# A change to a kernel

A Trainium2 kernel in Tile for eight cores. Each change is traced through the code before it is run; then its result is given, and at the end why.

## The inputs

From the reference program:

~~~python
kernel_name = 'mk_adj_ffn_d1_adj_r2_12a894'
_drawn_inputs = setup_float32
def setup_float32(seed: int=0):
    np.random.seed(seed)
    _w = jnp.asarray
    def _rec_inputs():
        import jax
        import jax.numpy as jnp
        _gk = jax.random.key(0)
        x = -0.0005207 + 1.001 * jax.random.normal(jax.random.fold_in(_gk, 1), (4096, 128), jnp.float32)
        _a = jax.random.bernoulli(jax.random.fold_in(_gk, 2), 0.00195312, (4096, 4096))
        _af = _a.astype(jnp.float32)
        adj = _af
        return (x, adj)
    x, adj = _rec_inputs()
    def _L0_gnn_setup():
        import jax, jax.numpy as jnp
        import numpy as np
        N, M, D = (4096, 4096, 128)
        GAMMA = 0.1
        NEG = -9000000000000000.0
        XAVIER_GAIN = 1.414
        key = jax.random.key(0)
        k1, k2, k3, k4, k5 = jax.random.split(key, 5)
        input1 = jax.random.normal(k1, (N, D), dtype=jnp.float32)
        input2 = jax.random.normal(k2, (M, D), dtype=jnp.float32)
        adj = (jax.random.uniform(k3, (N, M)) < 0.004).astype(jnp.float32)
        std = XAVIER_GAIN * float(np.sqrt(2.0 / (D + 1)))
        a1 = jax.random.normal(k4, (D, 1), dtype=jnp.float32) * std
        a2 = jax.random.normal(k5, (D, 1), dtype=jnp.float32) * std
        return {'input1': input1, 'input2': input2, 'adj': adj, 'a1': a1, 'a2': a2}
    _L0_gnn_all = _L0_gnn_setup()
    _L0_gnn_in = {k: v for k, v in _L0_gnn_all.items() if k in ('input2', 'a1', 'a2')}
    del _L0_gnn_all
    def _L0_ffn_setup():
        import jax, jax.numpy as jnp
        import numpy as np
        IN_CH = 128
        OUT_CH = 128
        key = jax.random.key(0)
        kx, kw, kb = jax.random.split(key, 3)
        x = jax.random.normal(kx, (8, 2048, IN_CH), dtype=jnp.float32)
        bound = 1.0 / np.sqrt(IN_CH)
        weight = jax.random.uniform(kw, (OUT_CH, IN_CH), dtype=jnp.float32, minval=-bound, maxval=bound)
        bias = jax.random.uniform(kb, (OUT_CH,), dtype=jnp.float32, minval=-bound, maxval=bound)
        return {'x': x, 'weight': weight, 'bias': bias}
    _L0_ffn_all = _L0_ffn_setup()
    _L0_ffn_in = {k: v for k, v in _L0_ffn_all.items() if k in ('weight', 'bias')}
    del _L0_ffn_all
    return {'x': x, 'adj': adj, 'L0_gnn_input2': _L0_gnn_in['input2'], 'L0_gnn_a1': _L0_gnn_in['a1'], 'L0_gnn_a2': _L0_gnn_in['a2'], 'L0_ffn_weight': _L0_ffn_in['weight'], 'L0_ffn_bias': _L0_ffn_in['bias']}
def setup_float32(seed=0):
    import zlib
    import numpy as np
    out = dict(_drawn_inputs(seed))
    spreads = {}
    factors = {'L0_ffn_bias': 3.466}
    for name, (base, spread) in spreads.items():
        noise = np.random.default_rng([zlib.crc32(name.encode()), seed]).standard_normal(out[name].shape)
        drawn = base * np.exp(spread * noise) if base else spread * noise
        out[name] = jnp.asarray(drawn.astype(out[name].dtype))
    for name, factor in factors.items():
        out[name] = (out[name] * factor).astype(out[name].dtype)
    return out
def setup_inputs():
    return {k: jnp.asarray(v).astype(jnp.bfloat16) for k, v in setup_float32(0).items()}
~~~

## The kernel

This version passes the check below.

~~~python
import math
import concourse.bass as bass
import concourse.tile as tile
from concourse import mybir
from concourse.masks import make_identity
BF = mybir.dt.bfloat16
F32 = mybir.dt.float32
I32 = mybir.dt.int32
ALU = mybir.AluOpType
ACT = mybir.ActivationFunctionType
AX = mybir.AxisListType
ET = mybir.EngineType
PSUM = bass.MemoryType.PSUM
N_IT = 4
N_JT = 32
LOG_SCALE = 72.0 * math.log(2.0)
LN_EPS = 1e-5
T_LIMIT = 20.0
RHO_LIMIT = 2.0 ** 25
NEG_BIG = -3.0e38
N_J1 = 24
POOL_U = range(25, 32)
HALVES = ((0, 0), (0, 1), (0, 2), (0, 3), (1, 0), (1, 1), (1, 2), (2, 0), (2, 1), (2, 2), (3, 0), (3, 1), (3, 2))
def input_shard_spec():
    return {
        "x": (("core_a", "core_b", "hbm"), None),
        "adj": (("core_a", "core_b", "hbm"), None),
    }
def kernel(tc, ins, outs):
    nc = tc.nc
    x, adj, vin = ins["x"], ins["adj"], ins["L0_gnn_input2"]
    a1, a2, wf, bias = ins["L0_gnn_a1"], ins["L0_gnn_a2"], ins["L0_ffn_weight"], ins["L0_ffn_bias"]
    out = outs[0]
    with (
        tc.tile_pool(name="const", bufs=1) as cp,
        tc.tile_pool(name="big", bufs=1) as bp,
        tc.tile_pool(name="work", bufs=2) as wp,
        tc.tile_pool(name="dram", bufs=1, space=bass.MemoryType.DRAM) as dp,
        tc.tile_pool(name="tp", bufs=3, space=PSUM) as tpp,
        tc.tile_pool(name="acc", bufs=1, space=PSUM) as accp,
        tc.tile_pool(name="misc", bufs=1, space=PSUM) as mp,
        tc.manual_schedule(engines={ET.PE, ET.DVE, ET.Activation, ET.SP, ET.Pool}),
    ):
        nc.scalar.preload_act_table_set("natural_log_exp_and_others")
        xs = cp.tile([128, N_IT, 128], BF, name="xs")
        nc.sync.dma_start(out=xs[:], in_=x[:, :].rearrange("(t p) d -> p t d", p=128))
        a1s = cp.tile([128, 1], BF, name="a1s")
        a2s = cp.tile([128, 1], BF, name="a2s")
        nc.scalar.dma_start(out=a1s[:], in_=a1[:, :])
        nc.scalar.dma_start(out=a2s[:], in_=a2[:, :])
        ws = cp.tile([128, 128], BF, name="ws")
        nc.scalar.dma_start(out=ws[:], in_=wf[:, :])
        bs = cp.tile([1, 128], BF, name="bs")
        vr = [bp.tile([128, 8, 128], BF, name=f"vr{g}") for g in range(4)]
        ar = {(it, g): bp.tile([128, 1024], BF, name=f"ar{it}_{g}") for it, g in HALVES}
        a2h = bp.tile([128, 12, 256], BF, name="a2h")
        def load_v(g):
            nc.sync.dma_start(out=vr[g][:], in_=vin[g * 1024:(g + 1) * 1024, :].rearrange("(p b) d -> p b d", b=8))
        def load_a(it, g):
            nc.sync.dma_start(out=ar[it, g][:], in_=adj[it * 128:(it + 1) * 128, g * 1024:(g + 1) * 1024])
        def load_a2():
            src = adj[128:512, 3072:4096].rearrange("(c p) (r f) -> r p c f", p=32, r=4)
            for r in range(4):
                nc.sync.dma_start(out=a2h[r * 32:(r + 1) * 32], in_=src[r])
        load_v(0)
        load_a(0, 0)
        load_v(1)
        load_v(2)
        load_v(3)
        for it, g in HALVES[1:10]:
            load_a(it, g)
        load_a2()
        for it, g in HALVES[10:]:
            load_a(it, g)
        nc.sync.dma_start(out=bs[:], in_=bias[:].rearrange("(a d) -> a d", a=1))
        warm = cp.tile([128, 128], BF, name="warm")
        nc.vector.memset(warm[:], 1.0)
        ones = cp.tile([128, 512], BF, name="ones")
        nc.vector.memset(ones[:], 1.0)
        nls = cp.tile([128, 1], F32, name="nls")
        nc.vector.memset(nls[:], -LOG_SCALE)
        epsc = cp.tile([128, 1], F32, name="epsc")
        nc.vector.memset(epsc[:], LN_EPS)
        tiny = cp.tile([128, 1], F32, name="tiny")
        nc.vector.memset(tiny[:], 1e-30)
        ident = cp.tile([128, 128], BF, name="ident")
        make_identity(nc, ident[:])
        identf = cp.tile([128, 128], F32, name="identf")
        make_identity(nc, identf[:])
        va = []
        for g in range(4):
            vg = bp.tile([128, 8, 130], BF, name=f"va{g}")
            nc.gpsimd.memset(vg[:, :, 128:130], 1.0)
            va.append(vg)
        wm = accp.tile([128, 512], F32, name="wm", tag="acc2")
        for _ in range(28):
            nc.tensor.matmul(wm[:, 0:128], lhsT=warm[:], rhs=warm[:], start=True, stop=True)
        ea = cp.tile([128, N_JT], F32, name="ea")
        eb = cp.tile([128, N_JT], F32, name="eb")
        t_all = cp.tile([128, N_JT], F32, name="t_all")
        tps = mp.tile([128, N_JT], F32, name="tps", tag="m")
        vq = [vr[g][:] for g in range(4)]
        tvs, vTs = {}, {}
        def v_trans(g):
            tvs[g] = tpp.tile([128, 1024], BF, name="tv", tag="tp")
            for b in range(8):
                nc.tensor.transpose(tvs[g][:, b * 128:(b + 1) * 128], vq[g][:, b, :], ident[:])
        def v_evac(g, on_act):
            vTs[g] = wp.tile([128, 1024], BF, name="vT")
            if on_act:
                nc.scalar.activation(vTs[g][:], tvs[g][:], ACT.Copy)
            else:
                nc.vector.tensor_copy(out=vTs[g][:], in_=tvs[g][:])
        def v_dot(g):
            for b in range(8):
                jt = g * 8 + b
                nc.tensor.matmul(tps[:, jt:jt + 1], lhsT=vTs[g][:, b * 128:(b + 1) * 128], rhs=a2s[:],
                                 start=(jt == 0), stop=(b == 7), skip_group_check=True)
        def v_exp(h):
            hs = slice(h * 16, (h + 1) * 16)
            nc.scalar.activation(ea[:, hs], tps[:, hs], ACT.Exp, bias=nls[:])
            nc.scalar.activation(eb[:, hs], tps[:, hs], ACT.Exp, bias=nls[:], scale=0.2)
        def v_aug(g):
            nc.gpsimd.tensor_copy(out=va[g][:, :, 0:128], in_=vq[g])
        aT = [bp.tile([128, N_J1 if it else N_JT, 128], BF, name=f"aT{it}") for it in range(N_IT)]
        aTx = bp.tile([128, N_JT - N_J1, 384], BF, name="aTx")
        tpa, accs = {}, {}
        def a_trans(k):
            src = ar[HALVES[k]][:].rearrange("p (k b) -> p b k", b=8)
            tpa[k] = tpp.tile([128, 1024], BF, name="tpa", tag="tp")
            for b in range(8):
                nc.tensor.transpose(tpa[k][:, b * 128:(b + 1) * 128], src[:, b, :], ident[:])
        def a_evac(k):
            it, g = HALVES[k]
            nc.scalar.activation(aT[it][:, g * 8:(g + 1) * 8, :].rearrange("p a b -> p (a b)"), tpa[k][:], ACT.Copy)
        def a_trans2():
            for b in range(8):
                nc.vector.transpose(out=aTx[:, b, :], in_=a2h[:, :, b::8])
        def product(it, jts, lhs, reg, first, last):
            if it not in accs:
                accs[it] = accp.tile([128, 512], F32, name=f"acc{it}", tag=f"acc{it}")
            for jt in jts:
                nc.tensor.matmul(accs[it][:, reg * 256:reg * 256 + 129], lhsT=lhs(jt),
                                 rhs=va[jt // 8][:, jt % 8, 0:129],
                                 start=(first and jt == 0), stop=(last and jt == N_JT - 1), skip_group_check=True)
        def agg(k):
            it, g = HALVES[k]
            product(it, range(g * 8, g * 8 + 8), lambda jt: aT[it][:, jt, :], 0, True, True)
        def agg2(it):
            product(it, range(N_J1, N_JT), lambda jt: aTx[:, jt - N_J1, it * 128 - 128:it * 128], 0, True, True)
        a1r = cp.tile([128, 128], BF, name="a1r")
        a1f = cp.tile([128, 1], F32, name="a1f")
        st = cp.tile([128, N_IT, 6], F32, name="st")
        mv = cp.tile([128, N_IT, 2], F32, name="mv")
        rs = cp.tile([128, N_IT], F32, name="rs")
        xn = cp.tile([128, N_IT, 128], BF, name="xn")
        xT = cp.tile([128, 512], BF, name="xT")
        rho = cp.tile([128, 512], BF, name="rho")
        chk = cp.tile([128, 2], F32, name="chk")
        s_bc = cp.tile([128, 512], F32, name="s_bc")
        xmb = cp.tile([128, N_IT, 128], F32, name="xmb")
        x0 = cp.tile([128, N_IT, 128], F32, name="x0")
        us = (bp.tile([128, N_J1, 512], BF, name="u1"), bp.tile([128, N_JT - N_J1, 512], BF, name="u2"))
        def u(jt):
            return us[jt // N_J1][:, jt % N_J1, :]
        def upper(jts):
            for jt in jts:
                eng = nc.gpsimd if jt in POOL_U else nc.vector
                eng.tensor_scalar(out=u(jt), in0=rho[:], scalar1=ea[:, jt:jt + 1], scalar2=eb[:, jt:jt + 1],
                                  op0=ALU.mult, op1=ALU.max)
        for t in range(N_IT):
            nc.vector.bn_stats(out=st[:, t, :], in_=xs[:, t, :])
        for t in range(N_IT):
            nc.vector.bn_aggr(out=mv[:, t, :], in_=st[:, t, :])
        nc.scalar.activation(rs[:], mv[:, :, 1], ACT.Ln, bias=epsc[:])
        nc.scalar.activation(rs[:], rs[:], ACT.Exp, scale=-0.5)
        wst = cp.tile([128, 1], F32, name="wst")
        wc = cp.tile([128, 128], BF, name="wc")
        nc.scalar.activation(wc[:], ws[:], ACT.Copy, scale=1.0 / 128.0, accum_out=wst[:])
        nc.gpsimd.tensor_scalar(out=wc[:], in0=ws[:], scalar1=wst[:], scalar2=None, op0=ALU.subtract)
        nc.vector.tensor_copy(out=a1f[:], in_=a1s[:])
        nc.vector.tensor_scalar(out=a1r[:], in0=ones[:, 0:128], scalar1=a1f[:], scalar2=None, op0=ALU.mult)
        v_trans(0)
        v_evac(0, False)
        a_trans(0)
        a_evac(0)
        v_trans(1)
        v_dot(0)
        for g in range(4):
            v_aug(g)
        for it in range(N_IT):
            nc.gpsimd.tensor_scalar(out=x0[:, it, :], in0=xs[:, it, :], scalar1=mv[:, it, 0:1], scalar2=None,
                                    op0=ALU.subtract)
        for t in range(N_IT):
            nc.vector.tensor_scalar(out=xn[:, t, :], in0=xs[:, t, :], scalar1=mv[:, t, 0:1], scalar2=rs[:, t:t + 1],
                                    op0=ALU.subtract, op1=ALU.mult)
        tx = tpp.tile([128, 1024], BF, name="tx", tag="tp")
        for t in range(N_IT):
            nc.tensor.transpose(tx[:, t * 128:(t + 1) * 128], xn[:, t, :], ident[:])
        nc.vector.tensor_copy(out=xT[:], in_=tx[:, 0:512])
        v_evac(1, False)
        v_trans(2)
        sp = accp.tile([128, 512], F32, name="sp", tag="acc3")
        nc.tensor.matmul(sp[:], lhsT=a1r[:], rhs=xT[:], start=True, stop=True)
        nc.scalar.activation(rho[:], sp[:], ACT.Exp, scale=0.8, accum_out=chk[:, 0:1])
        agg(0)
        v_dot(1)
        v_exp(0)
        v_evac(2, False)
        a_trans(1)
        a_evac(1)
        v_trans(3)
        v_dot(2)
        upper(range(0, 2))
        v_evac(3, False)
        a_trans(2)
        a_evac(2)
        v_dot(3)
        v_exp(1)
        nc.scalar.activation(t_all[:], tps[:], ACT.Copy)
        agg(1)
        upper(POOL_U)
        upper(range(2, 12))
        okc = cp.tile([128, 2], BF, name="okc")
        flag = cp.tile([1, 1], I32, name="flag")
        nc.vector.tensor_reduce(out=chk[:, 1:2], in_=t_all[:], axis=AX.X, op=ALU.max, apply_absolute_value=True)
        nc.vector.tensor_scalar(out=okc[:, 0:1], in0=chk[:, 1:2], scalar1=T_LIMIT, scalar2=None, op0=ALU.is_le)
        nc.vector.scalar_tensor_tensor(out=okc[:, 1:2], in0=chk[:, 0:1], scalar=RHO_LIMIT, in1=okc[:, 0:1],
                                       op0=ALU.is_le, op1=ALU.mult)
        upper(range(12, POOL_U[0]))
        wT = cp.tile([128, 128], BF, name="wT")
        bb = cp.tile([128, 128], F32, name="bb")
        misc = None
        n_h = len(HALVES)
        for k in range(3, n_h):
            a_trans(k)
            agg(k - 1)
            a_evac(k)
            if k == 6:
                nc.scalar.activation(s_bc[:], sp[:], ACT.Copy)
                misc = mp.tile([128, 512], F32, name="misc", tag="m")
                nc.tensor.matmul(misc[0:1, 0:1], lhsT=okc[:, 1:2], rhs=ones[:, 0:1], start=True, stop=False,
                                 skip_group_check=True)
                nc.tensor.matmul(misc[:, 128:256], lhsT=ones[0:1, 0:128], rhs=bs[:], start=False, stop=True,
                                 skip_group_check=True)
                nc.scalar.activation(bb[:], misc[:, 128:256], ACT.Copy)
                tw = tpp.tile([128, 1024], BF, name="tw", tag="tp")
                nc.tensor.transpose(tw[:, 0:128], wc[:], ident[:])
                nc.scalar.activation(wT[:], tw[:, 0:128], ACT.Copy)
                nc.vector.tensor_scalar(out=flag[:], in0=misc[0:1, 0:1], scalar1=127.5, scalar2=None, op0=ALU.is_lt)
        agg(n_h - 1)
        unsafe = nc.values_load(flag[0:1, 0:1], engines=[ET.DVE, ET.SP, ET.Activation], min_val=0, max_val=1)
        with tc.If(unsafe > 0):
            t_dram = dp.tile([4096], F32, name="t_dram")
            m_dram = dp.tile([512], F32, name="m_dram")
            with tc.tile_pool(name="slow", bufs=1) as fp:
                nc.sync.dma_start(out=t_dram[:].rearrange("(g p b) -> p g b", p=128, b=8),
                                  in_=t_all[:].rearrange("p (g b) -> p g b", b=8))
                t_bc = fp.tile([128, 1024], F32, name="t_bc")
                rows = fp.tile([128, 1024], BF, name="rows")
                pen = fp.tile([128, 1024], F32, name="pen")
                mt = fp.tile([128, N_IT, 4], F32, name="mt")
                for g in range(4):
                    gs = slice(g * 1024, (g + 1) * 1024)
                    nc.sync.dma_start(out=t_bc[:], in_=t_dram[gs].rearrange("(a n) -> a n", a=1).broadcast_to([128, 1024]))
                    for it in range(N_IT):
                        nc.sync.dma_start(out=rows[:], in_=adj[it * 128:(it + 1) * 128, gs])
                        nc.vector.tensor_scalar(out=pen[:], in0=rows[:], scalar1=0.0, scalar2=NEG_BIG,
                                                op0=ALU.is_le, op1=ALU.mult)
                        nc.vector.tensor_tensor(out=pen[:], in0=pen[:], in1=t_bc[:], op=ALU.add)
                        nc.vector.tensor_reduce(out=mt[:, it, g:g + 1], in_=pen[:], axis=AX.X, op=ALU.max)
                mt2 = fp.tile([128, N_IT], F32, name="mt2")
                nc.vector.tensor_reduce(out=mt2[:], in_=mt[:], axis=AX.X, op=ALU.max)
                nc.sync.dma_start(out=m_dram[:].rearrange("(t p) -> p t", p=128), in_=mt2[:])
                m = fp.tile([128, 512], F32, name="m")
                nc.sync.dma_start(out=m[:], in_=m_dram[:].rearrange("(a n) -> a n", a=1).broadcast_to([128, 512]))
                nc.vector.tensor_tensor(out=m[:], in0=m[:], in1=s_bc[:], op=ALU.add)
                nc.vector.scalar_tensor_tensor(out=m[:], in0=m[:], scalar=0.2, in1=m[:], op0=ALU.mult, op1=ALU.max)
                for jt in range(N_JT):
                    z = fp.tile([128, 512], F32, name="z")
                    nc.vector.tensor_scalar(out=z[:], in0=s_bc[:], scalar1=t_all[:, jt:jt + 1], scalar2=None, op0=ALU.add)
                    nc.vector.scalar_tensor_tensor(out=z[:], in0=z[:], scalar=0.2, in1=z[:], op0=ALU.mult, op1=ALU.max)
                    nc.vector.tensor_tensor(out=z[:], in0=z[:], in1=m[:], op=ALU.subtract)
                    nc.vector.tensor_scalar(out=z[:], in0=z[:], scalar1=0.0, scalar2=-200.0, op0=ALU.min, op1=ALU.max)
                    nc.scalar.activation(u(jt), z[:], ACT.Exp, bias=nls[:])
        ys, qs = {}, {}
        def epi_y(it):
            qs[it] = wp.tile([128, 2], F32, name="q", bufs=4)
            ys[it] = wp.tile([128, 128], F32, name="y", bufs=4)
            nc.scalar.activation(ys[it][:], accs[it][:, 0:128], ACT.Copy, scale=0.9)
            nc.scalar.activation(qs[it][:, 0:1], accs[it][:, 128:129], ACT.Ln, scale=0.1, bias=tiny[:])
            nc.scalar.activation(qs[it][:, 0:1], qs[it][:, 0:1], ACT.Exp, scale=-1.0)
            nc.gpsimd.tensor_tensor(out=ys[it][:], in0=ys[it][:], in1=x0[:, it, :], op=ALU.add)
        mine = bp.tile([128, N_IT, 128], BF, name="mine")
        every = bp.tile([128, N_IT, 1024], BF, name="every")
        w = [bp.tile([128, N_JT, 128], BF, name=f"w{it}") for it in range(N_IT)]
        def weights(it):
            nc.vector.tensor_tensor(out=w[it][:, 0:N_J1, :], in0=aT[it][:, 0:N_J1, :],
                                    in1=us[0][:, :, it * 128:(it + 1) * 128], op=ALU.min)
        def weights2(it):
            a = aT[0][:, N_J1:, :] if it == 0 else aTx[:, :, it * 128 - 128:it * 128]
            nc.vector.tensor_tensor(out=w[it][:, N_J1:, :], in0=a, in1=us[1][:, :, it * 128:(it + 1) * 128], op=ALU.min)
        def att(it, jts):
            product(it, jts, lambda jt: w[it][:, jt, :], 1, False, True)
        J1, J2 = range(N_J1), range(N_J1, N_JT)
        zs, fs, rss, svs, zTs = {}, {}, {}, {}, {}
        incs = []
        def epi_z(it):
            num, den = accs[it][:, 256:384], accs[it][:, 384:385]
            q = qs[it]
            nc.vector.tensor_scalar(out=q[:, 1:2], in0=den, scalar1=2.0 ** -110, scalar2=q[:, 0:1],
                                    op0=ALU.max, op1=ALU.mult)
            nc.vector.reciprocal(out=q[:, 1:2], in_=q[:, 1:2])
            z = zs[it] = wp.tile([128, 128], F32, name="z")
            nc.vector.scalar_tensor_tensor(out=z[:], in0=num, scalar=q[:, 1:2], in1=ys[it][:], op0=ALU.mult, op1=ALU.add)
            sv = svs[it] = wp.tile([128, 8], F32, name="sv")
            nc.vector.bn_stats(out=sv[:, 0:6], in_=z[:])
            nc.vector.bn_aggr(out=sv[:, 6:8], in_=sv[:, 0:6])
            nc.gpsimd.tensor_tensor(out=xmb[:, it, :], in0=z[:], in1=xmb[:, it, :], op=ALU.add)
        def epi_t(it):
            t = tpp.tile([128, 512], F32, name="zT", tag="tp")
            nc.tensor.transpose(t[:, 0:128], zs[it][:], identf[:])
            zT = zTs[it] = wp.tile([128, 128], BF, name="zTs")
            nc.scalar.activation(zT[:], t[:, 0:128], ACT.Copy)
            r = rss[it] = wp.tile([128, 1], F32, name="rr")
            nc.scalar.activation(r[:], svs[it][:, 7:8], ACT.Ln, bias=epsc[:])
            nc.scalar.activation(r[:], r[:], ACT.Exp, scale=-0.5)
        def epi_f(it):
            f = fs[it] = mp.tile([128, 512], F32, name="f", tag="m")
            nc.tensor.matmul(f[:, 0:128], lhsT=zTs[it][:], rhs=wT[:], start=True, stop=True)
        with tc.collective(replica_groups=[list(range(8))], shared_outs=[every[:]], sems=N_IT) as cc:
            def epi_o(it):
                nc.vector.scalar_tensor_tensor(out=mine[:, it, :], in0=fs[it][:, 0:128], scalar=rss[it][:],
                                               in1=xmb[:, it, :], op0=ALU.mult, op1=ALU.add)
                incs.append(cc.remote_dma_broadcast_einops(every[:, it], mine[:, it], remote_sem=cc.sems[it],
                                                           repeat="R (a b) f -> S (R a) (b f)", sizes={"a": 16, "b": 8}))
            epi_y(0)
            for it in range(N_IT):
                nc.gpsimd.tensor_scalar(out=xmb[:, it, :], in0=bb[:], scalar1=mv[:, it, 0:1], scalar2=None, op0=ALU.add)
            weights(0)
            weights(1)
            a_trans2()
            weights(2)
            weights2(0)
            weights2(1)
            weights(3)
            att(0, J1)
            agg2(1)
            epi_y(1)
            att(1, J1)
            agg2(2)
            agg2(3)
            epi_y(2)
            epi_y(3)
            att(0, J2)
            epi_z(0)
            weights2(2)
            att(1, J2)
            epi_t(0)
            epi_z(1)
            weights2(3)
            att(2, J1)
            epi_f(0)
            epi_o(0)
            epi_t(1)
            att(2, J2)
            epi_f(1)
            epi_o(1)
            epi_z(2)
            att(3, J1)
            epi_t(2)
            att(3, J2)
            epi_f(2)
            epi_o(2)
            epi_z(3)
            epi_t(3)
            epi_f(3)
            epi_o(3)
            for it in range(N_IT):
                cc.wait_inc(cc.sems[it], incs[it], acquire=[every[:, it]])
                nc.sync.dma_start(out=out[:, :].rearrange("(r t a b) d -> t r a (b d)", r=8, a=16, b=8)[it],
                                  in_=every[:, it])
~~~

## The check

Each version is built for the chip and then run in the instruction-level simulator with its race detector on. The run must end, and the outputs must be finite and agree with the reference within bounds. A version can fail by a data race, a semaphore race, a deadlock, NaN or inf, wrong values, a read of memory that it has not written, or a refusal by the build. The simulator fills memory that was never written with NaN and refuses most reads of bytes that still belong to an earlier tile. Tile gives a tile its slot at its first write; tiles of one tag take their slots in the order in which the code first writes them, while other ready work may be reordered; a deadlock over slots is found when the kernel is built.

## Change 1, to the kernel above

~~~diff
--- before.py
+++ after.py
@@ -51,6 +51,7 @@
         ws = cp.tile([128, 128], BF, name="ws")
         nc.scalar.dma_start(out=ws[:], in_=wf[:, :])
         bs = cp.tile([1, 128], BF, name="bs")
+        nc.scalar.dma_start(out=bs[:], in_=bias[:].rearrange("(a d) -> a d", a=1))
         vr = [bp.tile([128, 8, 128], BF, name=f"vr{g}") for g in range(4)]
         ar = {(it, g): bp.tile([128, 1024], BF, name=f"ar{it}_{g}") for it, g in HALVES}
         a2h = bp.tile([128, 12, 256], BF, name="a2h")
@@ -72,7 +73,6 @@
         load_a2()
         for it, g in HALVES[10:]:
             load_a(it, g)
-        nc.sync.dma_start(out=bs[:], in_=bias[:].rearrange("(a d) -> a d", a=1))
         warm = cp.tile([128, 128], BF, name="warm")
         nc.vector.memset(warm[:], 1.0)
         ones = cp.tile([128, 512], BF, name="ones")
@@ -215,10 +215,10 @@
         v_evac(3, False)
         a_trans(2)
         a_evac(2)
+        agg(1)
         v_dot(3)
         v_exp(1)
         nc.scalar.activation(t_all[:], tps[:], ACT.Copy)
-        agg(1)
         upper(POOL_U)
         upper(range(2, 12))
         okc = cp.tile([128, 2], BF, name="okc")
@@ -227,16 +227,21 @@
         nc.vector.tensor_scalar(out=okc[:, 0:1], in0=chk[:, 1:2], scalar1=T_LIMIT, scalar2=None, op0=ALU.is_le)
         nc.vector.scalar_tensor_tensor(out=okc[:, 1:2], in0=chk[:, 0:1], scalar=RHO_LIMIT, in1=okc[:, 0:1],
                                        op0=ALU.is_le, op1=ALU.mult)
-        upper(range(12, POOL_U[0]))
         wT = cp.tile([128, 128], BF, name="wT")
         bb = cp.tile([128, 128], F32, name="bb")
         misc = None
         n_h = len(HALVES)
-        for k in range(3, n_h):
+        def t_and_a(k):
             a_trans(k)
-            agg(k - 1)
+            agg(k - 2)
             a_evac(k)
-            if k == 6:
+        for k in range(3, 8):
+            if k > 3:
+                t_and_a(k)
+            else:
+                a_trans(k)
+                a_evac(k)
+            if k == 5:
                 nc.scalar.activation(s_bc[:], sp[:], ACT.Copy)
                 misc = mp.tile([128, 512], F32, name="misc", tag="m")
                 nc.tensor.matmul(misc[0:1, 0:1], lhsT=okc[:, 1:2], rhs=ones[:, 0:1], start=True, stop=False,
@@ -247,8 +252,9 @@
                 tw = tpp.tile([128, 1024], BF, name="tw", tag="tp")
                 nc.tensor.transpose(tw[:, 0:128], wc[:], ident[:])
                 nc.scalar.activation(wT[:], tw[:, 0:128], ACT.Copy)
-                nc.vector.tensor_scalar(out=flag[:], in0=misc[0:1, 0:1], scalar1=127.5, scalar2=None, op0=ALU.is_lt)
-        agg(n_h - 1)
+        upper(range(12, 20))
+        nc.vector.tensor_scalar(out=flag[:], in0=misc[0:1, 0:1], scalar1=127.5, scalar2=None, op0=ALU.is_lt)
+        upper(range(20, POOL_U[0]))
         unsafe = nc.values_load(flag[0:1, 0:1], engines=[ET.DVE, ET.SP, ET.Activation], min_val=0, max_val=1)
         with tc.If(unsafe > 0):
             t_dram = dp.tile([4096], F32, name="t_dram")
@@ -334,9 +340,6 @@
                                                in1=xmb[:, it, :], op0=ALU.mult, op1=ALU.add)
                 incs.append(cc.remote_dma_broadcast_einops(every[:, it], mine[:, it], remote_sem=cc.sems[it],
                                                            repeat="R (a b) f -> S (R a) (b f)", sizes={"a": 16, "b": 8}))
-            epi_y(0)
-            for it in range(N_IT):
-                nc.gpsimd.tensor_scalar(out=xmb[:, it, :], in0=bb[:], scalar1=mv[:, it, 0:1], scalar2=None, op0=ALU.add)
             weights(0)
             weights(1)
             a_trans2()
@@ -344,30 +347,37 @@
             weights2(0)
             weights2(1)
             weights(3)
-            att(0, J1)
-            agg2(1)
-            epi_y(1)
+            weights2(2)
+            for it in range(N_IT):
+                nc.gpsimd.tensor_scalar(out=xmb[:, it, :], in0=bb[:], scalar1=mv[:, it, 0:1], scalar2=None, op0=ALU.add)
+            for k in range(8, n_h):
+                t_and_a(k)
+                if k == 9:
+                    epi_y(0)
+                if k > 9:
+                    att(0, J1[(k - 10) * 8:(k - 9) * 8])
+            agg(n_h - 2)
+            agg(n_h - 1)
             att(1, J1)
-            agg2(2)
-            agg2(3)
-            epi_y(2)
-            epi_y(3)
+            for it in range(1, N_IT):
+                agg2(it)
+            for it in range(1, N_IT):
+                epi_y(it)
             att(0, J2)
             epi_z(0)
-            weights2(2)
+            weights2(3)
             att(1, J2)
+            epi_z(1)
+            att(2, J1)
             epi_t(0)
-            epi_z(1)
-            weights2(3)
-            att(2, J1)
+            att(2, J2)
             epi_f(0)
             epi_o(0)
             epi_t(1)
-            att(2, J2)
+            epi_z(2)
+            att(3, J1)
             epi_f(1)
             epi_o(1)
-            epi_z(2)
-            att(3, J1)
             epi_t(2)
             att(3, J2)
             epi_f(2)
~~~

### Trace

1. The diff, in order:
 - The `bs` load moves from the end of `nc.sync` to `nc.scalar`.
 - `agg(1)` moves before `v_dot(3)` (PE, bank acc0).
 - `upper(range(12, ...))` splits into 12..19 and 20..24, both after the pre-branch loop, with the `flag` write between them.
 - The half loop becomes `t_and_a(k)`, with `agg` lagging by two. Before the `If` it covers only k=3..7, and the misc block fires at k=5 (tags `m`, `tp`, acc3 read).
 - Halves 8..12 move inside the collective block, after the `weights` calls. `epi_y(0)` sits at k=9 and the `att(0, ...)` slices at k=10..12.
 - `weights2(2)`, `weights2(3)`, `agg2`, `epi_y`, `epi_z` and `epi_t` are reordered.

2. `bs` load. The out is `[1, 128]` BF and the in is the bias viewed as one row, the same shape as before. ACT is a legal hardware-DGE issuer by the Trainium skill's page on DMA. The reader is the `misc[:, 128:256]` matmul at k=5, traced after the load, so Tile gives it the completion wait. Closed.

3. Does early `agg(1)` have its operands? It reads `aT[0][:, 8:16, :]` from `a_evac(1)`, and `va[1]` from `v_aug(1)` plus the gpsimd memset of columns 128:130. All are written above it. acc0 was opened by `agg(0)` with start at jt=0, so jt 8..15 accumulate. Closed by those lines.

4. The agg sequence. k=3 has no agg. k=4 gives `agg(2)`, k=5 `agg(3)`, k=6 `agg(4)`, k=7 `agg(5)`. Later k=8 gives `agg(6)`, k=9 `agg(7)`, k=10 `agg(8)`, k=11 `agg(9)`, k=12 `agg(10)`, then `agg(11)` and `agg(12)`. Each half appears once. Starts with jt=0 fall on `agg(0)`, `agg(4)`, `agg(7)` and `agg(10)`, each the first matmul of its accumulator. `att` never starts a bank and comes after its bank's start, so it finds columns 256:385 clear and overwrites. Sound.

5. Slots of tag `tp` (3). PE first writes around the loop: tpa2, tpa3, tpa4, tpa5, tw, tpa6, tpa7. tpa5 needs tpa2 released by `a_evac(2)`, earlier on ACT. tw needs tpa3 released; tpa6 needs tpa4; tpa7 needs tpa5. Each evacuation precedes on ACT without needing the waiting transpose. Tag `m`: misc needs `tps` free; its last reader is the `t_all` copy, earlier on ACT. PE at k=5 waits for `okc`, on DVE after `upper(range(2, 12))`, which needs nothing later on PE. No cycle.

6. Moved `flag`. It reads `misc[0:1, 0:1]`, written at k=5, and follows uppers 12..19 on DVE. `values_load` comes after it. acc3: `s_bc` reads `sp` at k=5, while accs[3] is first written at `agg(10)`. Ordered by tag release. Uppers 20..24 still precede the `If`, so the slow branch's overwrite of `u(jt)` comes after them.

7. What is in `aT` when the branch ends? The evacuations so far are k=0..7. HALVES[4..6] are (1,0),(1,1),(1,2), so `aT[1]` is complete at 24 blocks. HALVES[7] is (2,0), so `aT[2]` holds only blocks 0..7. HALVES[8] and [9] are (2,1),(2,2), and HALVES[10..12] are (3,0),(3,1),(3,2), so `aT[3]` has no write at all.

8. Inside the collective the printed order, with the unchanged line between hunks, is `weights(0)`, `weights(1)`, `a_trans2()`, `weights(2)`, `weights2(0)`, `weights2(1)`, `weights(3)`, `weights2(2)`, then the `xmb` loop, then `for k in range(8, n_h): t_and_a(k)`. Question: does `weights(2)` read only written bytes? It reads `in0=aT[it][:, 0:N_J1, :]`, N_J1=24, so blocks 0..23. Blocks 8..15 come from `a_evac(8)` and 16..23 from `a_evac(9)`, both issued in code after this read.

9. Could Tile still put the evacuation first? Dependencies come from access history as the code is traced: an access seen later is a write after a read, so `a_evac(8)` is made to follow `weights(2)`, not precede it. DVE is also under `manual_schedule`, so its order is as written. Nothing else writes `aT[2][:, 8:24, :]`; `aT` is a one-buffer tile of tag `aT2` with no memset. The read meets bytes never written.

10. `weights(3)` is worse: `aT[3]` has had no first write, so it reads a tile with no contents and, by the slot rule, no slot yet. In the passing code all of k=3..12 ran before the `If`, so both reads had producers; the move removed them. On values, the transposes for k=8..12 still feed `agg`, but `w[2]` and `w[3]` are already computed from unwritten operands. `att(2, J1)` and `att(3, J1)` would carry that to the outputs.

11. `weights(0)`: `aT[0]` blocks 0..23 come from k=0,1,2 and `weights2(0)` blocks 24..31 from k=3, all earlier. `weights2(1)` and `weights2(2)` read `aTx`, written by `a_trans2()` above them. These are written.

12. Remaining places. `epi_y(0)` at k=9 follows `agg(3)`, and `att(0, J1[0:8])` at k=10 writes the same bank in another region; Tile serialises same-bank pairs of two engines. The slices are 0..7, 8..15, 16..23. `epi_y(1)` reads acc1 columns 0..128 after `agg2(1)`, with `att(1, J1)` partial in columns 256 up; the Trainium skill's PSUM page says a synchronised read in mid-accumulation is allowed. `xmb` reads `bb`, written before the branch. `epi_z(0)` follows `att(0, J2)` and `epi_y(0)`. `weights2(3)` precedes `att(3, J2)`. No further fault.

13. Weighing. The certain fault is `weights(2)` reading blocks 8..23 of `aT[2]` before any write, followed by `weights(3)` reading an entirely unwritten `aT[3]`. It holds on every schedule. NaN would be its consequence, met after the read itself; how the builder treats the slotless `aT[3]` is not printed, which leaves some room for a build-time stop. The version is expected to fail as a read of never-written memory.

Verdict before the run: it reads memory that it has not written, or goes out of bounds (chance of passing: 3 in 100).

### Result

The version read memory that it had not written, or went out of bounds.

~~~text
concourse.bass_interp.WorkerFailure: Worker process crashed during simulation: 1 (exit code 1), 2 (exit code 1), 3 (exit code 1), 4 (exit code 1), 5 (exit code 1), 6 (exit code 1), 7 (exit code 1), 8 (exit code 1)
Worker 1 raised RuntimeError: Attempt to read data for sbuf tensor aT2_229 (id: 45) accessed memory that's partially uninitialized
(The other workers' errors are in this exception's `raised`, and on stderr.)
~~~

## Trying a fix

Steps 8 and 10 found it: `aT2_229` is `aT[2]`, "partially uninitialized" when `weights(2)` runs; `weights(3)` has the same slip. Each must follow its evacuations, `a_evac(9)` and `a_evac(12)`, so only these two calls move and the halves stay late.

~~~diff
--- before.py
+++ after.py
@@ -344,8 +344,6 @@
             weights(1)
             a_trans2()
-            weights(2)
             weights2(0)
             weights2(1)
-            weights(3)
             weights2(2)
             for it in range(N_IT):
@@ -355,6 +353,8 @@
                 if k == 9:
                     epi_y(0)
+                    weights(2)
                 if k > 9:
                     att(0, J1[(k - 10) * 8:(k - 9) * 8])
+            weights(3)
             agg(n_h - 2)
             agg(n_h - 1)
~~~

`weights(2)` now follows the evacuations of halves 7 to 9, and `weights(3)` those of 10 to 12, so all 24 blocks are written. DVE waits there for ACT and PE, but PE reaches `a_trans(12)` needing only `w[0]` and `tp` slots, so no cycle forms. Both calls precede `att(2, J1)` and `att(3, J1)`. No space changes. The remaining risk is a hidden fault in the reordered epilogue; none appears in its slot order. Chance of passing: 88 in 100.

The patched version passed the check.

The run confirms that the reads of `weights(2)` and `weights(3)` now meet written bytes; the patched version was not run on a chip. The patch cures the fault with no order beyond what the reads need. It gives up only the early DVE place of `weights(2)` and `weights(3)`. The forecast's "needing only `w[0]` and `tp` slots" is false: `agg(8)` and `agg(9)` stand before `a_trans(12)` on PE, and they read blocks of `aT[2]` that `a_evac(8)` and `a_evac(9)` write. Those evacuations need nothing from `weights(2)` or `weights(3)`, so there is still no cycle. The two moves were not tested apart.

## Why change 1 failed

The rule comes from the language: dependencies follow code order, so an evacuation written after a read waits for that read, and nothing in this kernel places it before. In the original kernel every half was evacuated before the `If`, which protected both calls.

A chip would be harmed (not run): `w[2]` and `w[3]` would be built from leftover SBUF bytes and feed `att(2, J1)` and `att(3, J1)`, giving wrong outputs.

The trace in hindsight. The forecast of the trace was right, and step 8 decided it, on the count in step 7. Step 9 closed the way out through reordering. Steps 7, 8 and 9 hold when recounted. The result settles the doubt left in step 13: the build did not stop on the slotless `aT[3]`, since the error came from a simulator worker. The message names only `aT[2]`; the second fault, `weights(3)` in step 10, follows from the printed code, and the run stopped before it could report it.

To carry over. When a change moves producer calls (here `a_evac(8)` to `a_evac(12)`) later in a Tile kernel, list every reader that needs the bytes they write and check, block by block, that each stands in the code after the moved call that writes its blocks, since Tile orders by the code and will make the late write wait for the early read.
